# A change to a kernel

A Trainium2 kernel in raw Bass. Each change is traced through the code before it is run; then its result is given, and at the end why.

## The inputs

From the reference program:

~~~python
kernel_name = 'mk_adj_preln_d1_adj_r2_5029d9'
~~~

The reference program's inputs, by name, type and shape:

~~~text
x: float32 [2048, 256]
adj: int32 [2048, 2048]
nodemask: int32 [2048]
L0_gnn_h_target: float32 [2048, 256]
L0_gnn_ln1_scale: float32 [256]
L0_gnn_ln1_bias: float32 [256]
L0_gnn_Wq: float32 [256, 256]
L0_gnn_bq: float32 [256]
L0_gnn_Wk: float32 [256, 256]
L0_gnn_bk: float32 [256]
L0_gnn_Wv: float32 [256, 256]
L0_gnn_bv: float32 [256]
L0_gnn_Wo: float32 [256, 256]
L0_gnn_bo: float32 [256]
L0_gnn_ln2_scale: float32 [256]
L0_gnn_ln2_bias: float32 [256]
L0_gnn_W1: float32 [256, 1024]
L0_gnn_W2: float32 [1024, 256]
~~~

## The kernel

This version passes the check below. Parts that the changes do not touch are left out, as marked.

~~~python
from contextlib import ExitStack
import concourse.bass as bass
from concourse import mybir
F32 = mybir.dt.float32
F16 = mybir.dt.float16
BF16 = mybir.dt.bfloat16
I32 = mybir.dt.int32
ALU = mybir.AluOpType
ACT = mybir.ActivationFunctionType
AX = mybir.AxisListType.X
P = 128
N = 2048
D = 256
H = 8
HD = D // H
F = 4 * D
NT = N // P
DC = D // P
FC = F // P
TB = 512
TT = TB // P
NTB = N // TB
HALF = N // 2
UNITS = NTB * H
STEPS = NT
# ... lines 26 to 45 left out
GROUPS = ("t0", 0, 1, 2, 3)
SHIFT_STEP = 8
CT_AT = {(2, 2): 0, (2, 5): 1}
WO_AT = {(2, 11): 0, (3, 1): 1}
QT_AT = {(3, 5): 0, (3, 11): 1}
TARGET_STEPS = (8, 10, 13, 15)
QP_AT = {(4, 1): 0, (4, 11): 1}
# ... lines 53 to 58 stand in the diff
NORM_STEPS = H // 2
HIGH_AT = [3, 4, 5, 6, 7, 12, 13, 14]
LOW_AT = [4, 5, 6, 7, 13, 14, 15, 21]
DVE_LO = [(10, 14)] + [(4, 9, 14) if u % H == 5 else (2, 6, 10, 14) for u in range(1, UNITS - 2)] + [tuple(range(1, STEPS, 2))] * 2
def head_of(r):
    return r % 2 * TT + r // 2
def aux_job(u, s):
# ... lines 66 to 68 left out
    if k + 1 < NTB and (r, s) in QT_AT:
        return "qT", k + 1, QT_AT[r, s]
    if k + 1 < NTB and (r, s) in QP_AT:
        return "qp", k + 1, QP_AT[r, s]
    if k > 0 and (r, s) in CT_AT:
        return "cT", k - 1, CT_AT[r, s]
    if k > 0 and (r, s) in WO_AT:
        return "wo", k - 1, WO_AT[r, s]
# ... lines 77 to 81 left out
def aux_numbers():
    jobs = [("shift", 0)] + [aux_job(u, s) for u in range(UNITS) for s in range(STEPS) if aux_job(u, s)]
    jobs += [("cT", NTB - 1, c) for c in range(DC)] + [("wo", NTB - 1, i) for i in range(TT // 2)]
    return {job: i for i, job in enumerate(jobs)}
AUX = aux_numbers()
# ... lines 87 to 112 left out
def gnn_kernel(nc, x, adj, nodemask, h_target, ln1_scale, ln1_bias, Wq, bq, Wk, bk, Wv, bv, Wo, bo,
               ln2_scale, ln2_bias, W1, W2, out):
    with ExitStack() as top:
        def sb(name, shape, dt):
            return top.enter_context(nc.sbuf_tensor(name, shape, dt))
        def psum(name, shape, dt=F32):
            return top.enter_context(nc.psum_tensor(name, shape, dt))
        def sem(name):
            return top.enter_context(nc.semaphore(name))
        kT = sb("kT", [P, NTB, H, TB], F16)
        qT = sb("qT", [P, 2, H, TB], F16)
        v_sb = sb("v_sb", [P, NT, H, VS], F16)
        tgt = sb("tgt", [P, NT, D], F32)
        mask_nat = sb("mask_nat", [P, 2, TT, N], BF16)
        nT = sb("nT", [P, NTB, DC, TB], F32)
        w_f16 = sb("w_f16", [P, 4 * DC * F], F16)
        prob = sb("prob", [P, SLOTS, TB], F32)
        prob_lo = sb("prob_lo", [P, SLOTS, TB], F16)
        raw = sb("raw", [P, 2, TT * H * VW], F32)
        adj_in = sb("adj_in", [P, 2, HALF], I32)
        cT = sb("cT", [P, DC, TB], F32)
        nTq = sb("nTq", [P, 2, DC, TB], F32)
# ... lines 135 to 140 stand in the diff
        ident16 = sb("ident16", [P, P], F16)
        ones16 = sb("ones16", [P, P], F16)
        feat_all = sb("feat_all", [P, DC], F32)
        dead_w = sb("dead_w", [P, P], BF16)
        mean_v = sb("mean_v", [P, H, VS], F16)
        shift = sb("shift", [P, TT, SHIFT_ROW + 1], F16)
        half_max = sb("half_max", [P, 2, 2, TT], F32)
# ... lines 148 to 156 stand in the diff
        mv_x = sb("mv_x", [P, NT, 2], F32)
        mv_z = sb("mv_z", [P, NT, 2], F32)
        col_z = sb("col_z", [P, 4, NT], F32)
# ... lines 160 to 164 left out
        col_l = sb("col_l", [P, 2, 2 * TT], F32)
        LN1_G, LN1_B, BK, BQ, BO, BV, LN2_G, LN2_B, RES_B, Q_B = (cols[:, i, :] for i in range(10))
        std_z, rstd_z, neg_z, neg_x = (col_z[:, i, :] for i in range(4))
# ... lines 168 to 173 stand in the diff
        unread = src_flat[:, 2 * TB:(2 + 2 * DC) * TB].bitcast(BF16).rearrange("p (c g t) -> p c g t", c=DC, g=NTB)
# ... lines 175 to 180 stand in the diff
            prob_lo[:, 4 * i:4 * i + 4, :].rearrange("p b t -> p (b t)").bitcast(I32) for i in range(SLOTS // 4)]
        cnorm = q_stage[:, :, :, :].rearrange("p r c t -> p (r c t)").bitcast(F32).rearrange("p (t d) -> p t d", d=D)
        w_f32 = nT[:, :, :, :].rearrange("p g c t -> p (g c t)")
        w1 = w_f32[:, 0:DC * F].rearrange("p (c n) -> p c n", c=DC)
        w2 = w_f32[:, DC * F:DC * F + FC * D].rearrange("p (c n) -> p c n", c=FC)
        w1_hi, w1_lo = (w_f16[:, i * DC * F:(i + 1) * DC * F].rearrange("p (c n) -> p c n", c=DC) for i in range(2))
        w2_hi, w2_lo = (w_f16[:, (2 + i) * DC * F:(3 + i) * DC * F].rearrange("p (c n) -> p c n", c=FC) for i in range(2))
        xin = mask_nat[:, 0, :, :].rearrange("p t s -> p (t s)").bitcast(F32).rearrange("p (t d) -> p t d", d=D)
        rows2 = adj_in[:, :, :].bitcast(F32).rearrange("p b s -> p (b s)")[:, 0:2 * D].rearrange("p (k d) -> p k d", k=2)
# ... lines 190 to 196 stand in the diff
        early = [psum(f"early{i}", [P, HALF]) for i in range(2)]
        score = [psum(f"score{i}", [P, TB]) for i in range(2)]
        ctx = psum("ctx", [P, TB])
        aux = psum("aux", [P, TB])
        ctx_v = ctx[:, 0:TT * VW].rearrange("p (t w) -> p t w", w=VW)
        up = score
        row = [early[1][:, i * TB:i * TB + D] for i in range(2)]
        hp = [early[0][:, c * TB:(c + 1) * TB] for c in range(DC)]
        x_in, tgt_in = [sem(f"x_in{i}") for i in range(NTB)], [sem(f"tgt_in{i}") for i in range(NTB)]
        vec_in, node_in, cols_ready, wk_in, wv_in, wq_in, wo_in = sem("vec_in"), sem("node_in"), sem("cols_ready"), sem("wk_in"), sem("wv_in"), sem("wq_in"), sem("wo_in")
        adj_here = [sem(f"adj_here{i}") for i in range(PAIRS)]
        k_placed, q_placed = [[sem(f"k_placed{c}_{g}") for g in range(TT)] for c in range(NTB)], [sem(f"q_placed{g}") for g in range(TT)]
        ones_placed = sem("ones_placed")
        made, zeroed, wq_scaled = sem("made"), sem("zeroed"), sem("wq_scaled")
        dve_link, act_link, pool_link = sem("dve_link"), sem("act_link"), sem("pool_link")
        node_01, turned, node_ready, bc_ready, bc_done = sem("node_01"), sem("turned"), sem("node_ready"), sem("bc_ready"), sem("bc_done")
        negx_ready, z_done, var_z, std_done, rstd_done = sem("negx_ready"), sem("z_done"), sem("var_z"), sem("std_done"), sem("rstd_done")
        var_t, std_t_done, rstd_t_done = sem("var_t"), sem("std_t_done"), sem("rstd_t_done")
        xh_src, xh_last, xh_tgt = sem("xh_src"), sem("xh_last"), sem("xh_tgt")
        tp_ready, nT_done, nT_masked = sem("tp_ready"), sem("nT_done"), sem("nT_masked")
        kq_ready, kq_hi, kq_lo = sem("kq_ready"), sem("kq_hi"), sem("kq_lo")
        bias_mm, res_b, q_b = sem("bias_mm"), sem("res_b"), sem("q_b")
        v_ready, v_hi, v_lo, v_out, v_lo_pool = sem("v_ready"), sem("v_hi"), sem("v_lo"), sem("v_out"), sem("v_lo_pool")
        mask_dve, mask_pool = sem("mask_dve"), sem("mask_pool")
        early_ready, max_done = sem("early_ready"), sem("max_done")
        shift_ready = sem("shift_ready")
        score_ready, exp_done = sem("score_ready"), sem("exp_done")
        lo_sem = {"dve": sem("lo_dve"), "pool": sem("lo_pool")}
        ctx_done, ctx_out = sem("ctx_done"), sem("ctx_out")
        aux_ready, aux_done = sem("aux_ready"), sem("aux_done")
        feat_done, mean_ready, mean_hi, mean_done = sem("feat_done"), sem("mean_ready"), sem("mean_hi"), sem("mean_done")
# ... lines 228 to 233 stand in the diff
        up_ready, gelu_ready, g_hi_done, g_lo_done = sem("up_ready"), sem("gelu_ready"), sem("g_hi_done"), sem("g_lo_done")
        down_ready, y_done, stored = sem("down_ready"), sem("y_done"), [sem(f"stored{i}") for i in range(4)]
        t1_done, m2_done, r_done = sem("t1_done"), sem("m2_done"), sem("r_done")
# ... lines 237 to 247 left out
        def proj_bank(g, m):
            return early[0][:, m * TB:(m + 1) * TB] if g == 1 else (ctx, aux)[m][:, :]
        def value_bank(i):
            if i < 2:
                return early[1][:, i * TB:(i + 1) * TB]
            return ((ctx, aux) if i in (4, 5) else score)[i % 2][:, :]
# ... lines 254 to 260 left out
        def q_block(k):
            return qT[:, k % 2, :, :]
# ... lines 263 to 273 left out
        with nc.Block() as block:
            @block.sync
            def _(sp):
# ... lines 277 to 286 left out
                def place(dst, stage, g, part, r, done):
                    sp.dma_start(dst[r * HD:(r + 1) * HD, 2 * g:2 * g + 2, :].rearrange("p h t -> p (h t)"),
                                 stage[g * HD:(g + 1) * HD, part, :, :].rearrange("p m t -> p (m t)")).then_inc(done, 16)
                def place_q(k, groups):
                    for g in groups:
                        for r, part in enumerate((0, 1, 0)):
# ... lines 293 to 302 left out
                sp.dma_start(node_i[:, :], nodemask.rearrange("(t p) -> t p", p=P)).then_inc(node_in, 16)
                for i, v in enumerate((ln1_scale, ln1_bias, bk, bq, bo, bv, ln2_scale, ln2_bias)):
                    sp.dma_start(vec_r[DC * i:DC * (i + 1), :], v.rearrange("(c p) -> c p", p=P)).then_inc(vec_in, 16)
                sp.dma_start(wo[:, :, :], Wo.rearrange("(c p) n -> p c n", p=P)).then_inc(wo_in, 16)
                sp.dma_start(src[:, TT:2 * TT, :], rows(x, 1)).then_inc(x_in[1], 16)
                sp.dma_start(wq[:, :, :], Wq.rearrange("(c p) n -> p c n", p=P)).then_inc(wq_in, 16)
# ... lines 309 to 343 left out
                sp.wait_ge(v_ready, NT // 2)
                sp.wait_ge(feat_done, DC)
                for i, (dst, w) in enumerate(((w1, W1), (w2, W2))):
                    sp.dma_start(dst, w.rearrange("(c p) n -> p c n", p=P)).then_inc(w_in[i], 16)
                for u in range(UNITS):
                    k, r = divmod(u, H)
                    if k + 1 < NTB:
# ... lines 351 to 353 left out
                        if r == 4:
                            sp.wait_ge(aux_done, AUX["qp", k + 1, 1] + 1)
# ... lines 356 to 362 left out
                for n in range(NT):
                    sp.wait_ge(y_done, n + 1)
                    sp.dma_start(out[n * P:(n + 1) * P, :], yout[:, n % 4, :]).then_inc(stored[n % 4], 16)
                for i in range(4):
                    sp.wait_ge(stored[i], NT // 4 * 16)
            @block.tensor
            def _(pe):
                def mm(dst, w, m, start, stop, **more):
                    return nc.tensor.matmul(dst, w, m, start=start, stop=stop, **more)
                def turn_rows(g):
                    what = GROUPS[g]
                    if what == "t0":
                        pe.wait_ge(xh_tgt, TT)
                    else:
                        pe.wait_ge(*((xh_src, TT * (what + 1)) if what < NTB - 1 else (xh_last, TT)))
                    for c in range(DC):
                        if g > 0:
                            pe.wait_ge(nT_done, DC * (g - 1) + c + 1)
                        for t in range(TT):
                            tile = tgt[:, t, c * P:(c + 1) * P] if what == "t0" else src[:, what * TT + t, c * P:(c + 1) * P]
                            last = nc.tensor.transpose(score[c][:, t * P:(t + 1) * P], tile, ident32[:, :])
                        last.then_inc(tp_ready, 1)
                def project(g):
                    what = GROUPS[g]
                    if what == "t0":
                        pe.wait_ge(wq_scaled, 1)
                        pe.wait_ge(nT_done, DC)
                    else:
                        pe.wait_ge(wk_in, 16)
                        pe.wait_ge(nT_masked, DC * (what + 1))
                    if g == 1:
                        pe.wait_ge(bc_done, 1)
                    for m in range(DC):
                        if g == 0 and m == 1:
                            pe.wait_ge(q_b, 1)
                        if g > 1:
# ... lines 399 to 405 stand in the diff
                    bank = value_bank(i)
                    if i == 0:
                        pe.wait_ge(bc_done, 2)
                        pe.wait_ge(wv_in, 16)
                    elif i in (2, 3):
                        pe.wait_ge(nT_done, DC * (len(GROUPS) - 1) + i - 1)
# ... lines 412 to 415 left out
                    for two in range(2):
                        n = 2 * i + two
                        for c in range(DC):
                            last = mm(bank[:, two * D:(two + 1) * D], nT[:, n // TT, c, n % TT * P:(n % TT + 1) * P],
                                      wkv[:, 1, c, :], c == 0, c == DC - 1)
                    last.then_inc(v_ready, 1)
                def early_scores(e, i):
# ... lines 423 to 437 left out
                    last = mm(early[e % 2][:, i * TB:(i + 1) * TB], q_block(k)[0:ROWS, h, t * P:(t + 1) * P],
# ... lines 439 to 441 left out
                def scores(n):
                    u, m = divmod(n, STEPS)
                    k, h = divmod(u, H)
                    if m == 0:
                        pe.wait_ge(aux_done, AUX["shift", u] + 1)
# ... lines 447 to 454 left out
                    for t in range(TT):
                        mm(score[n % 2][:, t * P:(t + 1) * P], mask_nat[:, k % 2, t, m * P:(m + 1) * P], nidentb[:, :],
                           t == 0, False, skip_group_check=True)
                    last = mm(score[n % 2][:, :], kT[0:ROWS + 1, m // TT, h, m % TT * P:(m % TT + 1) * P],
                              q_block(k)[0:ROWS + 1, h, :], False, True, skip_group_check=True)
                    last.then_inc(score_ready, 1)
                def context(n):
                    u, m = divmod(n, STEPS)
                    if m == 0:
                        if u == 0:
                            pe.wait_ge(mean_done, 2)
                            value_read(pe, V_DVE - 1)
                            pe.wait_ge(v_lo_pool, NT // 2 - V_DVE)
# ... lines 468 to 472 left out
                    if m == STEPS - 1:
                        mm(ctx_v, dead_w[:, :], mean_v[:, head_of(u % H), 0:VW].unsqueeze(1).to_broadcast([P, TT, VW]), False, False,
                           skip_group_check=True)
                    v_h = v_sb[:, m, head_of(u % H), 0:VW]
                    for t in range(TT):
                        part = slice(t * P, (t + 1) * P)
                        mm(ctx_v[:, t, :], prob_hi(n % SLOTS)[:, part], v_h, m == 0 and t == 0, False, skip_group_check=True)
                        last = mm(ctx_v[:, t, :], prob_lo[:, n % SLOTS, part], v_h, False, m == STEPS - 1, skip_group_check=True)
                    last.then_inc(ctx_done, 1)
                def aux_free(job):
                    if AUX[job] > 0:
                        pe.wait_ge(aux_done, AUX[job])
                def shift_row(u):
# ... lines 486 to 489 left out
                    for t in range(TT):
                        last = mm(aux[0:SHIFT_ROW + 1, t * P:(t + 1) * P], shift[:, t, :], ident16[:, :], True, True)
                    last.then_inc(aux_ready, 1)
                def mean_values():
                    pe.wait_ge(feat_done, DC)
                    value_read(pe, 4)
                    for c in range(DC):
                        last = mm(ctx[:, 0:D], feat_all[:, c:c + 1].to_broadcast([P, P]), wkv[:, 1, c, :], c == 0, c == DC - 1)
                    last.then_inc(mean_ready, 1)
                def turn_context(k, c):
                    pe.wait_ge(cn_done, TT * (k + 1))
                    aux_free(("cT", k, c))
                    for t in range(TT):
                        last = nc.tensor.transpose(aux[:, t * P:(t + 1) * P], cnorm[:, t, c * P:(c + 1) * P], ident32[:, :])
                    last.then_inc(aux_ready, 1)
# ... lines 505 to 516 stand in the diff
                    pe.wait_ge(xh_tgt, TT * (k + 1))
                    aux_free(("qT", k, c))
                    for t in range(TT):
                        last = nc.tensor.transpose(aux[:, t * P:(t + 1) * P], tgt[:, k * TT + t, c * P:(c + 1) * P], ident32[:, :])
                    last.then_inc(aux_ready, 1)
# ... lines 522 to 528 stand in the diff
                    pe.wait_ge(x2_done, TT * (k + 1))
                    for t in range(TT):
                        last = nc.tensor.transpose(bank[:, t * P:(t + 1) * P], tgt[:, k * TT + t, c * P:(c + 1) * P], ident32[:, :])
                    return last
                pe.wait_ge(made, 3)
                pe.wait_ge(vec_in, PAIRS * 16)
                nc.tensor.transpose(ctx[:, 0:NT], vec_r[:, :], ident32[0:NT, 0:NT]).then_inc(turned, 1)
                pe.wait_ge(node_01, 1)
                nc.tensor.transpose(aux[:, 0:NT], node_r[:, :], ident32[0:NT, 0:NT]).then_inc(turned, 1)
                pe.wait_ge(node_ready, 1)
                for n in range(NT):
                    bank = early[n // PAIRS]
                    last = mm(bank[:, n % PAIRS * P:(n % PAIRS + 1) * P], node_b[:, n:n + 1].to_broadcast([P, P]), identb[:, :],
# ... lines 542 to 545 left out
                for m in range(DC):
                    for c in range(DC):
                        last = mm(ctx[:, m * WIDE:(m + 1) * WIDE], wo[:, c, m * P:(m + 1) * P], BV[:, c:c + 1].to_broadcast([P, WIDE]), c == 0, c == DC - 1)
                last.then_inc(bias_mm, 1)
                for i in range(UNREAD):
                    mm(score[1][:, 0:P], identb[:, :], identb[:, :], True, True)
# ... lines 552 to 554 left out
                for m in range(DC):
                    for c in range(DC):
                        last = mm(aux[:, m * WIDE:(m + 1) * WIDE], wq[:, c, m * P:(m + 1) * P], BO[:, c:c + 1].to_broadcast([P, WIDE]), c == 0, c == DC - 1)
# ... lines 558 to 563 left out
                for i in range(UNREAD_LATER):
                    mm(early[1][:, TB:TB + P], identb[:, :], identb[:, :], True, True)
# ... lines 566 to 574 left out
                for e in range(2, RAMP + 2):
# ... lines 576 to 579 left out
                    if e < NT // 2:
# ... lines 581 to 587 left out
                for u in range(UNITS):
                    k, r = divmod(u, H)
                    for s in range(STEPS):
# ... lines 591 to 608 left out
                        else:
                            if (r, s) in HT_AT:
                                aux_free(("hT", 0, HT_AT[r, s]))
                                turn_normed(0, HT_AT[r, s], aux).then_inc(aux_ready, 1)
# ... lines 613 to 633 left out
                def down_products(k):
# ... lines 635 to 637 left out
                    for t in range(TT):
# ... lines 639 to 641 left out
                        part = slice(t * P, (t + 1) * P)
                        terms = [(a, w, f) for f in range(FC) for a, w in ((g_hi, w2_hi), (g_hi, w2_lo), (g_lo, w2_hi))]
                        for i, (a, w, f) in enumerate(terms):
                            last = mm(row[t % 2], a[:, k % 2, f, part], w[:, f, :], i == 0, i == len(terms) - 1)
# ... lines 646 to 675 left out
            def _(act):
# ... lines 677 to 681 left out
                def affine(dst, tile, scale, bias):
                    return nc.scalar.activation(dst, tile, ACT.Identity, bias=bias, scale=scale)
                def last_sources():
                    act.wait_ge(rstd_done, NTB)
                    for n in range((NTB - 1) * TT, NT):
                        affine(src[:, n, :], src[:, n, :], rstd_z[:, n:n + 1], neg_z[:, n:n + 1]).then_inc(xh_last, 1)
                def rectify(c):
                    act.wait_ge(negx_ready, c + 1)
                    for t in range(TT):
                        n = c * TT + t
                        nc.scalar.activation(src[:, n, :], src[:, n, :], ACT.Relu, bias=neg_x[:, n:n + 1]).then_inc(z_done, 1)
                def deviation(c):
                    act.wait_ge(var_z, c + 1)
                    part = slice(c * TT, (c + 1) * TT)
                    nc.scalar.activation(std_z[:, part], std_z[:, part], ACT.Sqrt).then_inc(std_done, 1)
                def target_deviation(k):
                    act.wait_ge(var_t, TT * (k + 1))
                    part = slice(k * TT, (k + 1) * TT)
                    nc.scalar.activation(rstd_t[:, part], mv_t[:, part, 1], ACT.Sqrt, bias=eps_c).then_inc(std_t_done, 1)
                def features(g):
                    what = GROUPS[g]
# ... lines 703 to 709 stand in the diff
                        affine(dst, score[c][:, :], LN1_G[:, c:c + 1], bias[:, c:c + 1]).then_inc(nT_done, 1)
                def high_parts(g):
                    what = GROUPS[g]
                    for m in range(DC):
                        act.wait_ge(kq_ready, DC * g + m + 1)
                        if what == "t0":
                            act.wait_ge(q_b, 1)
                            dst, bias = q_stage[:, 0, m, :], Q_B
                        else:
                            dst, bias = k_stage[:, what, 0, m, :], BK
                        nc.scalar.activation(dst, proj_bank(g, m), ACT.Identity, bias=bias[:, m:m + 1]).then_inc(kq_hi, 1)
                def feature_sum(c):
                    act.wait_ge(nT_masked, DC * NTB)
                    nc.scalar.activation(unread[:, c, :, :], nT[:, :, c, :], ACT.Copy, accum_out=feat_all[:, c:c + 1]).then_inc(feat_done, 1)
                def high_values(i):
                    act.wait_ge(v_ready, i + 1)
                    if i >= V_DVE:
                        if i >= V_DVE + 2:
                            act.wait_ge(v_lo_pool, i - V_DVE - 1)
                        nc.scalar.activation(v_full[:, i % 2, :], value_bank(i), ACT.Copy).then_inc(v_out, 1)
                        act.wait_ge(v_out, i - V_DVE + 1)
                    bank = (value_bank(i) if i < V_DVE else v_full[:, i % 2, :]).rearrange("p (t h d) -> p t h d", t=2, h=H)
                    nc.scalar.activation(v_sb[:, 2 * i:2 * i + 2, :, 0:HD], bank, ACT.Copy).then_inc(v_hi, 1)
# ... lines 733 to 740 left out
                def job_here(*job):
                    act.wait_ge(aux_ready, AUX[job] + 1)
                def negated(u):
                    act.wait_ge(max_done, (u + 1) * PAIRS)
                    if u > 0:
                        act.wait_ge(aux_ready, AUX["shift", u - 1] + 1)
                    else:
                        act.wait_ge(zeroed, 2)
                    nc.scalar.activation(shift[:, :, SHIFT_ROW], half_max[:, u % 2, 1, :], ACT.Copy, scale=-1.0).then_inc(
                        shift_ready, 1)
                def row_out(u):
                    job_here("shift", u)
                    nc.scalar.activation(q_block(u // H)[SHIFT_ROW:SHIFT_ROW + 1, u % H, :], aux[SHIFT_ROW:SHIFT_ROW + 1, :],
                                         ACT.Copy).then_inc(aux_done, 1)
                def context_out(u):
                    act.wait_ge(ctx_done, (u + 1) * STEPS)
                    nc.scalar.activation(raw_of(u // H)[:, :, head_of(u % H), :], ctx_v, ACT.Copy).then_inc(ctx_out, 1)
                def mean_high():
                    act.wait_ge(mean_ready, 1)
                    nc.scalar.activation(mean_v[:, :, 0:HD], ctx[:, 0:D].rearrange("p (h d) -> p h d", h=H), ACT.Copy,
                                         scale=MEAN_W).then_inc(mean_hi, 1)
                def context_norm(k, t, part):
                    if t == 0 and part == 0:
# ... lines 764 to 766 left out
                    if part == 0:
                        act.wait_ge(csum_done, TT * k + t + 1)
                    for h in (2 * part, 2 * part + 1):
                        last = nc.scalar.activation(cnorm[:, t, h * HD:(h + 1) * HD], raw_of(k)[:, t, h, 0:HD], ACT.Copy,
                                                    scale=rden[:, t * H + h:t * H + h + 1])
                    if part == NORM_STEPS - 1:
# ... lines 773 to 779 stand in the diff
                                         ACT.Copy).then_inc(aux_done, 1)
                def row_deviation(k, width):
                    act.wait_ge(var_l, k + 1)
                    nc.scalar.activation(rstd_l[:, 0:width], mv_l[:, 0:width, 1], ACT.Sqrt, bias=eps_c).then_inc(std_l, 1)
                def second_norm(k, t):
                    act.wait_ge(rstd_l_done, k + 1)
                    tile = tgt[:, k * TT + t, :]
                    affine(tile, tile, rstd_l[:, t:t + 1], neg_l[:, t:t + 1]).then_inc(x2_done, 1)
                def target_norm(k, t):
                    if k < 3:
                        act.wait_ge(rstd_t_done, k + 1)
                        scale, bias, i = rstd_t, neg_t, k * TT + t
                    else:
                        act.wait_ge(rstd_l_done, 1)
                        scale, bias, i = rstd_l, neg_l, TT + t
                    tile = tgt[:, k * TT + t, :]
# ... lines 796 to 802 stand in the diff
                def weight_high(i):
                    act.wait_ge(w_in[i // 4], 16)
                    w, hi, j = (w1, w1_hi, i) if i < 4 else (w2, w2_hi, i - 4)
                    flat = [a.rearrange("p c n -> p (c n)")[:, j * TB:(j + 1) * TB] for a in (hi, w)]
                    nc.scalar.activation(flat[0], flat[1], ACT.Copy).then_inc(w_hi, 1)
                def normed_high(k, c, bank):
# ... lines 809 to 812 left out
                    read, count = (h_done, DC * (k - 1) + c + 1) if k > 0 else (aux_done, AUX["hT", 0, c] + 1)
                    affine(h_full[:, c, :], bank, LN2_G[:, c:c + 1], LN2_B[:, c:c + 1]).then_inc(read, 1)
                    act.wait_ge(read, count)
                    nc.scalar.activation(h_bufs[k % 2][:, 0, c, :], h_full[:, c, :], ACT.Copy).then_inc(h_hi, 1)
# ... lines 817 to 820 left out
                for i in range(2):
                    act.wait_ge(bc_ready, i + 1)
                    nc.scalar.activation(node_bc[:, i * HALF:(i + 1) * HALF], early[i][:, :], ACT.Copy).then_inc(bc_done, 1)
# ... lines 824 to 849 left out
                for i in range(5, NT // 2):
# ... lines 851 to 856 left out
                for u in range(UNITS):
                    k, r = divmod(u, H)
                    for s in range(STEPS):
# ... lines 860 to 865 left out
                        if job == ("shift", u + 1):
                            negated(u + 1)
                        if aux_job(u, s - 1) == ("shift", u + 1):
                            row_out(u + 1)
# ... lines 870 to 875 stand in the diff
                            if r == 2 and s in TARGET_STEPS:
                                target_norm(k + 1, TARGET_STEPS.index(s))
                            if (r, s - 1) in QT_AT:
                                query_features(k + 1, QT_AT[r, s - 1])
# ... lines 880 to 884 left out
                        if k > 0:
                            for part in range(NORM_STEPS):
                                if (r, s - part) in NORM_AT:
                                    context_norm(k - 1, NORM_AT.index((r, s - part)), part)
                            if (r, s - 1) in CT_AT:
                                context_T(k - 1, CT_AT[r, s - 1])
# ... lines 891 to 894 left out
                            if r == 5 and s in (2, 4, 7, 11):
                                second_norm(k - 1, (2, 4, 7, 11).index(s))
                        if k == NTB - 1:
                            if (r, s - 1) in HT_AT:
                                job_here("hT", 0, HT_AT[r, s - 1])
                                normed_high(0, HT_AT[r, s - 1], aux[:, :])
                context_out(UNITS - 1)
                def gelus(k, f):
# ... lines 903 to 910 left out
                    nc.scalar.activation(g_hi[:, k % 2, f, :], gelu[:, f % 2, :], ACT.Copy).then_inc(g_hi_done, 1)
# ... lines 912 to 937 left out
            def _(dve):
# ... lines 939 to 943 left out
                def row_stats(dst, mv, tile, n):
                    link(nc.vector.bn_stats(dst[:, n, :], tile))
                    return nc.vector.bn_aggr(mv[:, n, :], dst[:, n, :])
                def stats_of(dst, mv, tile, first):
                    for t in range(TT):
                        last = nc.vector.bn_stats(dst[:, first + t, :], tile(t))
                    link(last)
                    for t in range(TT):
                        last = nc.vector.bn_aggr(mv[:, first + t, :], dst[:, first + t, :])
# ... lines 953 to 956 left out
                def target_norm(k):
                    part = slice(k * TT, (k + 1) * TT)
                    dve.wait_ge(std_t_done, k + 1)
                    link(nc.vector.reciprocal(rstd_t[:, part], rstd_t[:, part]))
                    nc.vector.scalar_tensor_tensor(out=neg_t[:, part], in0=mv_t[:, part, 0], scalar=-1.0, in1=rstd_t[:, part],
                                                   op0=ALU.mult, op1=ALU.mult).then_inc(rstd_t_done, 1)
                def first_stats(c):
                    dve.wait_ge(x_in[c], 16)
                    part = slice(c * TT, (c + 1) * TT)
                    link(stats_of(st_x, mv_x, lambda t: src[:, c * TT + t, :], c * TT))
                    nc.vector.tensor_scalar(neg_x[:, part], mv_x[:, part, 0], -1.0, None, ALU.mult).then_inc(negx_ready, 1)
                def second_stats(c):
                    part = slice(c * TT, (c + 1) * TT)
                    nc.vector.tensor_scalar(std_z[:, part], mv_x[:, part, 1], EPS, EPS * EPS, ALU.mult, ALU.add)
                    dve.wait_ge(z_done, TT * (c + 1))
                    link(stats_of(st_x, mv_z, lambda t: src[:, c * TT + t, :], c * TT))
                    nc.vector.tensor_tensor(std_z[:, part], mv_z[:, part, 1], std_z[:, part], ALU.add).then_inc(var_z, 1)
                def second_scale(c):
                    part = slice(c * TT, (c + 1) * TT)
                    dve.wait_ge(std_done, c + 1)
                    link(nc.vector.reciprocal(rstd_z[:, part], std_z[:, part]))
                    nc.vector.scalar_tensor_tensor(out=neg_z[:, part], in0=mv_z[:, part, 0], scalar=-1.0, in1=rstd_z[:, part],
                                                   op0=ALU.mult, op1=ALU.mult).then_inc(rstd_done, 1)
                def low_parts(g):
                    what = GROUPS[g]
                    for m in range(DC):
                        dve.wait_ge(kq_hi, DC * g + m + 1)
                        bias = Q_B if what == "t0" else BK
                        hi, lo = ((q_stage[:, i, m, :] if what == "t0" else k_stage[:, what, i, m, :]) for i in range(2))
                        nc.vector.scalar_tensor_tensor(out=lo, in0=proj_bank(g, m), scalar=bias[:, m:m + 1], in1=hi,
                                                       op0=ALU.add, op1=ALU.subtract).then_inc(kq_lo, 1)
                def low_values(i):
                    dve.wait_ge(v_hi, i + 1)
                    bank = value_bank(i).rearrange("p (t h d) -> p t h d", t=2, h=H)
                    tiles = slice(2 * i, 2 * i + 2)
                    nc.vector.tensor_tensor(v_sb[:, tiles, :, HD:2 * HD], bank, v_sb[:, tiles, :, 0:HD],
                                            ALU.subtract).then_inc(v_lo, 1)
                def mean_low():
                    dve.wait_ge(mean_hi, 1)
# ... lines 996 to 1001 stand in the diff
                    if k > 0 and i == 0:
                        masks_free(dve, k)
                    nc.vector.tensor_scalar(mask_half(k, i), adj_home(k, i), 0.0, BIG, ALU.is_equal, ALU.mult).then_inc(mask_dve, 1)
                def maxima(e):
# ... lines 1006 to 1013 left out
                    nc.vector.tensor_tensor_reduce(out=early[e % 2][:, :], in0=early[e % 2][:, :],
                                                   in1=mask_nat[:, k % 2, t, half * HALF:(half + 1) * HALF], scale=1.0,
                                                   scalar=half_max[:, u % 2, 0, t:t + 1] if half else -SHIFT_MAX,
                                                   op0=ALU.subtract, op1=ALU.max,
                                                   accum_out=half_max[:, u % 2, half, t:t + 1]).then_inc(max_done, 1)
                def low_part(n):
                    dve.wait_ge(exp_done, n + 1)
                    nc.vector.tensor_tensor(prob_lo[:, n % SLOTS, :], prob[:, n % SLOTS, :], prob_hi(n % SLOTS),
                                            ALU.subtract).then_inc(lo_sem["dve"], 1)
                def query_low(k, m):
                    dve.wait_ge(q_hi, DC * (k - 1) + m + 1)
                    nc.vector.scalar_tensor_tensor(out=q_stage[:, 1, m, :], in0=aux[:, :], scalar=Q_B[:, m:m + 1],
                                                   in1=q_stage[:, 0, m, :], op0=ALU.add, op1=ALU.subtract).then_inc(aux_done, 1)
# ... lines 1027 to 1038 left out
                def lead_stats(k, t, last):
                    if t == 0:
                        dve.wait_ge(aux_done, AUX["wo", k, 1] + 1)
# ... lines 1042 to 1054 left out
                def normed_low(k, c):
                    dve.wait_ge(h_hi, DC * k + c + 1)
                    nc.vector.tensor_tensor(h_bufs[k % 2][:, 1, c, :], h_full[:, c, :], h_bufs[k % 2][:, 0, c, :],
                                            ALU.subtract).then_inc(h_lo, 1)
                dve.wait_ge(node_in, 16)
                nc.vector.tensor_scalar(node_r[:, :], node_i[:, :], 1.0, None, ALU.is_equal).then_inc(node_01, 1)
                first_stats(0)
                dve.wait_ge(turned, 2)
                nc.vector.tensor_copy(cols[:, 0:PAIRS, :].rearrange("p v c -> p (v c)"), ctx[:, 0:NT])
                nc.vector.tensor_copy(node_f[:, :], aux[:, 0:NT])
                nc.vector.tensor_copy(node_b[:, :], aux[:, 0:NT]).then_inc(node_ready, 1)
# ... lines 1066 to 1071 left out
                nc.vector.tensor_tensor(RES_B, BO, LN1_B, ALU.add).then_inc(res_b, 1)
                dve.wait_ge(wq_in, 16)
                nc.vector.tensor_scalar(wq[:, :, :], wq[:, :, :], INV_SQRT_HD, None, ALU.mult).then_inc(wq_scaled, 1)
                first_stats(1)
                dve.wait_ge(bias_mm, 2)
                nc.vector.scalar_tensor_tensor(out=Q_B, in0=BQ, scalar=INV_SQRT_HD, in1=wide(aux), op0=ALU.mult,
                                               op1=ALU.subtract).then_inc(q_b, 1)
# ... lines 1079 to 1109 left out
                for u in range(UNITS):
                    k, r = divmod(u, H)
                    for j in range(PAIRS):
                        for s in (2 * j - 1, 2 * j):
                            if k == NTB - 1 and (r, s - 2) in HT_AT:
# ... lines 1115 to 1120 stand in the diff
                            maxima(e)
                        if u == 0 and j == 3:
                            target_stats(2)
                        if u == 1 and j in (4, 5):
# ... lines 1125 to 1130 stand in the diff
                            if r == 2 and j < TT and k == 1:
                                next_stats(NTB - 1, j)
                            if r == 3 and 3 <= j < 3 + TT:
                                lead_stats(k - 1, j - 3, j == 2 + TT)
                            if r == 4 and j == 2:
                                lead_scale(k - 1, lead_width(k - 1))
                def gelu_low(k, f):
                    dve.wait_ge(g_hi_done, FC * k + f + 1)
                    nc.vector.tensor_tensor(g_lo[:, k % 2, f, :], gelu[:, f % 2, :], g_hi[:, k % 2, f, :],
                                            ALU.subtract).then_inc(g_lo_done, 1)
# ... lines 1141 to 1163 left out
                for f in range(FC):
                    gelu_low(0, f)
                    if f < TT:
# ... lines 1167 to 1172 stand in the diff
                    if f == 3:
                        shifted_rows(1)
                block_low(2)
                for t in range(TT):
# ... lines 1177 to 1192 left out
            def _(pool):
# ... lines 1194 to 1198 left out
                def low_part(n):
                    pool.wait_ge(exp_done, n + 1)
                    nc.gpsimd.tensor_tensor(prob_lo[:, n % SLOTS, :], prob[:, n % SLOTS, :], prob_hi(n % SLOTS),
                                            ALU.subtract).then_inc(lo_sem["pool"], 1)
                def affine(tile, scale, bias):
                    return nc.gpsimd.tensor_scalar(tile, tile, scale, bias, ALU.mult, ALU.add)
                def source_norm(c):
                    pool.wait_ge(rstd_done, c + 1)
                    for t in range(TT):
                        n = c * TT + t
                        affine(src[:, n, :], rstd_z[:, n:n + 1], neg_z[:, n:n + 1]).then_inc(xh_src, 1)
                def target_norm(t):
                    pool.wait_ge(rstd_t_done, 1)
                    affine(tgt[:, t, :], rstd_t[:, t:t + 1], neg_t[:, t:t + 1]).then_inc(xh_tgt, 1)
                def drop_sources(c):
                    for d in range(DC):
                        pool.wait_ge(nT_done, DC * (c + 1) + d + 1)
                        nc.gpsimd.tensor_tensor(nT[:, c, d, :], nT[:, c, d, :], node_bc[:, c * TB:(c + 1) * TB],
# ... lines 1217 to 1220 left out
                def low_values(i):
                    pool.wait_ge(v_hi, i + 1)
                    full = v_full[:, i % 2, :].rearrange("p (t h d) -> p t h d", t=2, h=H)
                    tiles = slice(2 * i, 2 * i + 2)
                    nc.gpsimd.tensor_tensor(v_sb[:, tiles, :, HD:2 * HD], full, v_sb[:, tiles, :, 0:HD], ALU.subtract).then_inc(v_lo_pool, 1)
# ... lines 1226 to 1228 left out
                    nc.gpsimd.tensor_tensor(r[:, :, 0:HD], r[:, :, 0:HD], r[:, :, HD:2 * HD], ALU.add).then_inc(csum_done, 1)
                def weight_low(i):
                    pool.wait_ge(w_hi, i + 1)
# ... lines 1232 to 1237 stand in the diff
                    last = nc.gpsimd.memset(m[:, :], 0.0)
                link(last)
                for m, one in ((identb, 1.0), (ident32, 1.0), (nidentb, -1.0), (ident16, 1.0)):
# ... lines 1241 to 1260 left out
                for i in range(V_DVE, NT // 2):
                    low_values(i)
                for u in range(UNITS):
                    k, r = divmod(u, H)
                    for m in range(STEPS):
                        if m not in DVE_LO[u]:
# ... lines 1267 to 1272 stand in the diff
                    context_sum(NTB - 1, t)
                pool.wait_ge(rows_in, 32)
                for k in range(NTB):
                    if k == 0:
                        pool.wait_ge(aux_ready, AUX["hT", 0, 1] + 1)
# ... lines 1278 to 1290 left out
def kernel(**inputs):
# ... lines 1292 to 1301 left out
    out = nc.dram_tensor("out_y", (N, D), mb.dt.from_np(np.dtype("float32")), kind="ExternalOutput").ap()
# ... lines 1303 to 1305 left out
~~~

## The check

Each version is built for the chip and then run in the instruction-level simulator with its race detector on. The run must end, and the outputs must be finite and agree with the reference within bounds. A version can fail by a data race, a semaphore race, a deadlock, NaN or inf, wrong values, a read of memory that it has not written, or a refusal by the build. The simulator fills memory that was never written with NaN and refuses most reads of bytes that still belong to an earlier tile.

## Change 1, to the kernel above

~~~diff
--- before.py
+++ after.py
@@ -53,6 +53,9 @@
 HT_AT = {(5, 1): 0, (5, 4): 1}
 MASK_DVE = [(1, 0), (2, 3), (2, 6), (3, 2), (3, 7), (4, 3), (4, 7), (5, 3)]
 LOAD_AT = [0, 0, 1, 2, 2, 3, 4, 4]
+T_HIGH = {0: [(1, 1), (1, 2)], 1: [(3, 8), (3, 14)]}
+T_LOW = {0: [(1, 2), (1, 3)], 1: [(5, 1), (5, 5)]}
+WO_UNIT = 2
 FIRST_DVE = 6
 SUM_AT = [(0, 3), (0, 11), (1, 5), (1, 11)]
 NORM_AT = [(0, 7), (1, 1), (1, 7), (1, 12)]
@@ -135,6 +138,7 @@
         q_stage = sb("q_stage", [P, 2, DC, TB], F16)
         wq = sb("wq", [P, DC, D], F32)
         wo = sb("wo", [P, DC, D], F32)
+        wo_parts = sb("wo_parts", [P, 2, DC, D], F16)
         ident32 = sb("ident32", [P, P], F32)
         identb = sb("identb", [P, P], BF16)
         nidentb = sb("nidentb", [P, P], BF16)
@@ -148,9 +152,6 @@
         rden = sb("rden", [P, TT * H], F32)
         node_f = sb("node_f", [P, NT], F32)
         node_b = sb("node_b", [P, NT], BF16)
-        node_i = sb("node_i", [NT, P], I32)
-        node_r = sb("node_r", [NT, P], F32)
-        vec_r = sb("vec_r", [NT, P], F32)
         cols = sb("cols", [P, 10, DC], F32)
         big = sb("big", [P, 3], F32)
         st_x = sb("st_x", [P, NT, 6], F32)
@@ -168,6 +169,9 @@
         rstd_t, neg_t = col_t[:, 0, :], col_t[:, 1, :]
         rstd_l, neg_l = col_l[:, 0, :], col_l[:, 1, :]
         big_c, eps_c, warm_c = (big[:, i:i + 1] for i in range(3))
+        node_r, vec_r, node_rows = (q_stage[0:NT, :, :, :].rearrange("p r c t -> p (r c t)").bitcast(F32)[:, i * P:(i + 1) * P]
+                                    for i in range(3))
+        node_i = node_rows.bitcast(I32)
         src = raw[:, :, :].rearrange("p k c -> p (k c)")[:, 0:NT * D].rearrange("p (t d) -> p t d", d=D)
         src_flat = raw[:, :, :].rearrange("p k c -> p (k c)")
         v_full = src_flat[:, 0:2 * TB].rearrange("p (b t) -> p b t", b=2)
@@ -175,6 +179,10 @@
         k_stage = mask_nat[:, 1, :, :].rearrange("p t s -> p (t s)").bitcast(F16).rearrange(
             "p (b r c t) -> p b r c t", b=NTB, r=2, c=DC)
         node_bc = qT[:, 1, 0:4, :].rearrange("p h t -> p (h t)").bitcast(BF16)
+        t_full = [nTq[:, 1, :, :], cT[:, :, :], cT[:, :, :], cT[:, :, :]]
+        t_parts = [nTq[:, i, :, :].rearrange("p c t -> p (c t)").bitcast(F16).rearrange("p (r c t) -> p r c t", r=2, c=DC)
+                   for i in range(2)]
+        c_parts = cT[:, :, :].rearrange("p c t -> p (c t)").bitcast(F16).rearrange("p (r c t) -> p r c t", r=2, c=DC)
         wkv = cT[:, :, :].rearrange("p c t -> p (c t)").rearrange("p (k c d) -> p k c d", k=2, c=DC)
         adj0 = [adj_in[:, i, :] for i in range(2)] + [
             prob[:, 2 * i:2 * i + 2, :].bitcast(I32).rearrange("p b t -> p (b t)") for i in range(SLOTS // 2)] + [
@@ -190,7 +198,7 @@
         yout = adj_in[:, :, :].bitcast(F32).rearrange("p b s -> p (b s)")[:, 2 * D:6 * D].rearrange("p (k d) -> p k d", k=4)
         g_hi, g_lo = (kT[:, 2 * i:2 * i + 2, :, :].rearrange("p c h t -> p (c h t)").rearrange("p (b f t) -> p b f t", b=2, f=FC)
                       for i in range(2))
-        h_bufs = [nTq[:, 0, :, :].rearrange("p c t -> p (c t)").bitcast(F16).rearrange("p (r c t) -> p r c t", r=2, c=DC),
+        h_bufs = [t_parts[0],
                   qT[:, 0, 0:4, :].rearrange("p h t -> p (h t)").rearrange("p (r c t) -> p r c t", r=2, c=DC)]
         h_full = nT[:, 0, :, :]
         gelu = qT[:, 0, 4:8, :].rearrange("p h t -> p (h t)").bitcast(F32).rearrange("p (b t) -> p b t", b=2)
@@ -228,6 +236,7 @@
         den_done, csum_done, cn_done = sem("den_done"), sem("csum_done"), sem("cn_done")
         var_l, std_l, rstd_l_done, x2_done = sem("var_l"), sem("std_l"), sem("rstd_l_done"), sem("x2_done")
         q_hi = sem("q_hi")
+        t_hi, t_lo, c_hi, wo_hi, wo_lo = sem("t_hi"), sem("t_lo"), sem("c_hi"), sem("wo_hi"), sem("wo_lo")
         w_in, w_hi, w_lo = [sem(f"w_in{i}") for i in range(2)], sem("w_hi"), sem("w_lo")
         rows_in, xin_in = sem("rows_in"), sem("xin_in")
         hp_ready, h_done, h_hi, h_lo = sem("hp_ready"), sem("h_done"), sem("h_hi"), sem("h_lo")
@@ -399,7 +408,7 @@
                             pe.wait_ge(kq_lo, DC * (0 if g == 2 else g - 1) + m + 1)
                         for c in range(DC):
                             w = wq[:, c, m * P:(m + 1) * P] if what == "t0" else wkv[:, 0, c, m * P:(m + 1) * P]
-                            r = nTq[:, 0, c, :] if what == "t0" else nT[:, what, c, :]
+                            r = t_full[0][:, c, :] if what == "t0" else nT[:, what, c, :]
                             last = mm(proj_bank(g, m), w, r, c == 0, c == DC - 1)
                         last.then_inc(kq_ready, 1)
                 def values(i):
@@ -505,12 +514,18 @@
                 def out_row(k, t):
                     if t % 2 == 0:
                         aux_free(("wo", k, t // 2))
+                    if t == 0:
+                        pe.wait_ge(wo_lo, 1)
+                        pe.wait_ge(t_lo, DC * (k + 1))
                     dst = aux[:, t % 2 * D:(t % 2 + 1) * D]
+                    part = slice(t * P, (t + 1) * P)
                     for c in range(DC):
-                        mm(dst, cT[:, c, t * P:(t + 1) * P], wo[:, c, :], c == 0, False, skip_group_check=True)
+                        for a, w in ((0, 0), (0, 1), (1, 0)):
+                            mm(dst, c_parts[:, a, c, part], wo_parts[:, w, c, :], c == a == w == 0, False, skip_group_check=True)
                     for c in range(DC):
-                        last = mm(dst[:, c * P:(c + 1) * P], nTq[:, k % 2, c, t * P:(t + 1) * P], ident32[:, :], False,
-                                  c == DC - 1, skip_group_check=True)
+                        for a in range(2):
+                            last = mm(dst[:, c * P:(c + 1) * P], t_parts[k % 2][:, a, c, part], ident16[:, :], False,
+                                      c == DC - 1 and a == 1, skip_group_check=True)
                     if t % 2 == 1:
                         last.then_inc(aux_ready, 1)
                 def turn_targets(k, c):
@@ -522,7 +537,7 @@
                 def queries(k, m, c):
                     if c == 0:
                         aux_free(("qp", k, m))
-                    last = mm(aux[:, :], wq[:, c, m * P:(m + 1) * P], nTq[:, k % 2, c, :], c == 0, c == DC - 1)
+                    last = mm(aux[:, :], wq[:, c, m * P:(m + 1) * P], t_full[k][:, c, :], c == 0, c == DC - 1)
                     if c == DC - 1:
                         last.then_inc(aux_ready, 1)
                 def turn_normed(k, c, bank):
@@ -703,7 +718,7 @@
                     for c in range(DC):
                         act.wait_ge(tp_ready, DC * g + c + 1)
                         if what == "t0":
-                            dst, bias = nTq[:, 0, c, :], RES_B
+                            dst, bias = t_full[0][:, c, :], RES_B
                             act.wait_ge(res_b, 1)
                         else:
                             dst, bias = nT[:, what, c, :], LN1_B
@@ -773,7 +788,9 @@
                         last.then_inc(cn_done, 1)
                 def context_T(k, c):
                     job_here("cT", k, c)
-                    nc.scalar.activation(cT[:, c, :], aux[:, :], ACT.Copy).then_inc(aux_done, 1)
+                    if c == 0 and k + 1 < NTB:
+                        act.wait_ge(t_lo, DC * (k + 2))
+                    nc.scalar.activation(c_parts[:, 0, c, :], aux[:, :], ACT.Copy).then_inc(c_hi, 1)
                 def rows_out(k, i):
                     job_here("wo", k, i)
                     nc.scalar.activation(tgt[:, k * TT + 2 * i:k * TT + 2 * i + 2, :].rearrange("p t d -> p (t d)"), aux[:, :],
@@ -796,7 +813,15 @@
                     affine(tile, tile, scale[:, i:i + 1], bias[:, i:i + 1]).then_inc(xh_tgt, 1)
                 def query_features(k, c):
                     job_here("qT", k, c)
-                    affine(nTq[:, k % 2, c, :], aux[:, :], LN1_G[:, c:c + 1], RES_B[:, c:c + 1]).then_inc(aux_done, 1)
+                    affine(t_full[k][:, c, :], aux[:, :], LN1_G[:, c:c + 1], RES_B[:, c:c + 1]).then_inc(aux_done, 1)
+                def feature_high(k, c):
+                    if c == 0:
+                        act.wait_ge(*((t_lo, DC) if k == 1 else (nT_done, DC)))
+                        if k > 1:
+                            act.wait_ge(aux_ready, AUX["wo", k - 2, 1] + 1)
+                    nc.scalar.activation(t_parts[k % 2][:, 0, c, :], t_full[k][:, c, :], ACT.Copy).then_inc(t_hi, 1)
+                def output_high():
+                    nc.scalar.activation(wo_parts[:, 0, :, :], wo[:, :, :], ACT.Copy).then_inc(wo_hi, 1)
                 def query_high(k, m):
                     job_here("qp", k, m)
                     nc.scalar.activation(q_stage[:, 0, m, :], aux[:, :], ACT.Identity, bias=Q_B[:, m:m + 1]).then_inc(q_hi, 1)
@@ -870,6 +895,12 @@
                         if u == 1 and s == 3:
                             for b in (1, 2):
                                 target_deviation(b)
+                        if k == 0 and (r, s) in T_HIGH[0]:
+                            feature_high(0, T_HIGH[0].index((r, s)))
+                        if k + 1 < NTB and (r, s) in T_HIGH[1]:
+                            feature_high(k + 1, T_HIGH[1].index((r, s)))
+                        if u == WO_UNIT and s == 6:
+                            output_high()
                         if s == 6 and u in HIGH_AT:
                             weight_high(HIGH_AT.index(u))
                         if k + 1 < NTB:
@@ -996,6 +1027,13 @@
                     nc.vector.scalar_tensor_tensor(out=mean_v[:, :, HD:2 * HD], in0=ctx[:, 0:D].rearrange("p (h d) -> p h d", h=H),
                                                    scalar=MEAN_W, in1=mean_v[:, :, 0:HD], op0=ALU.mult,
                                                    op1=ALU.subtract).then_inc(mean_done, 1)
+                def feature_low(k, c):
+                    dve.wait_ge(t_hi, DC * k + c + 1)
+                    parts = t_parts[k % 2]
+                    nc.vector.tensor_tensor(parts[:, 1, c, :], t_full[k][:, c, :], parts[:, 0, c, :], ALU.subtract).then_inc(t_lo, 1)
+                def context_low(k, c):
+                    dve.wait_ge(c_hi, DC * k + c + 1)
+                    nc.vector.tensor_tensor(c_parts[:, 1, c, :], aux[:, :], c_parts[:, 0, c, :], ALU.subtract).then_inc(aux_done, 1)
                 def make_mask(k, i):
                     slot, use = adj_use(k, i)
                     dve.wait_ge(adj_here[slot], 16 * use)
@@ -1115,6 +1153,8 @@
                                 normed_low(0, HT_AT[r, s - 2])
                             if k + 1 < NTB and (r, s - 3) in QP_AT:
                                 query_low(k + 1, QP_AT[r, s - 3])
+                            if k > 0 and (r, s - 1) in CT_AT:
+                                context_low(k - 1, CT_AT[r, s - 1])
                         for n in lo_here(u, j):
                             low_part(n)
                         for e in pairs_at(u, j):
@@ -1125,6 +1165,10 @@
                             target_norm(j - 3)
                         if k + 1 < NTB and (r, j) in MASK_DVE:
                             make_mask(k + 1, MASK_DVE.index((r, j)))
+                        if k == 0 and (r, j) in T_LOW[0]:
+                            feature_low(0, T_LOW[0].index((r, j)))
+                        if k + 1 < NTB and (r, j) in T_LOW[1]:
+                            feature_low(k + 1, T_LOW[1].index((r, j)))
                         if k > 0:
                             if r == 0 and j == 1:
                                 denominators(k - 1)
@@ -1167,6 +1211,8 @@
                         context_norm(NTB - 1, f)
                     if f == 5:
                         block_low(1)
+                    if f in (6, 7):
+                        context_low(NTB - 1, f - 6)
                 shifted_rows(0)
                 for f in range(FC):
                     gelu_low(1, f)
@@ -1232,6 +1278,9 @@
                     lo, w, hi = (a.rearrange("p c n -> p (c n)")[:, i % 4 * TB:(i % 4 + 1) * TB]
                                  for a in ((w1_lo, w1, w1_hi) if i < 4 else (w2_lo, w2, w2_hi)))
                     nc.gpsimd.tensor_tensor(lo, w, hi, ALU.subtract).then_inc(w_lo, 1)
+                def output_low():
+                    pool.wait_ge(wo_hi, 1)
+                    nc.gpsimd.tensor_tensor(wo_parts[:, 1, :, :], wo[:, :, :], wo_parts[:, 0, :, :], ALU.subtract).then_inc(wo_lo, 1)
                 nc.gpsimd.memset(ones16[:, :], 1.0).then_inc(made, 1)
                 nc.gpsimd.memset(dead_w[:, :], DEAD_W).then_inc(made, 1)
                 for m in (ident32, identb, nidentb, ident16):
@@ -1267,6 +1316,8 @@
                             low_part(u * STEPS + m)
                         if k > 0 and (r, m) in SUM_AT:
                             context_sum(k - 1, SUM_AT.index((r, m)))
+                        if m == 12 and u == WO_UNIT:
+                            output_low()
                         if m == 12 and u in LOW_AT:
                             weight_low(LOW_AT.index(u))
                 for t in range(TT):
~~~

### Trace

1. Hunks in order.
 - Constants `T_HIGH`, `T_LOW`, `WO_UNIT`: schedule slots.
 - `wo_parts` [P,2,2,256] F16 (2048 B per partition) is added. `node_i`, `node_r`, `vec_r` (512 B each) become views of `q_stage`.
 - `t_full` is `nTq[:,1]` for block 0 and `cT` for blocks 1 to 3. `t_parts[i]` is `nTq[:,i]` as fp16 high and low; `c_parts` is the same view of `cT`. `h_bufs[0]` is now `t_parts[0]`, the same bytes.
 - New semaphores `t_hi`, `t_lo`, `c_hi`, `wo_hi`, `wo_lo`.
 - PE: `project`, `out_row` and `queries` change operands; `out_row` gains two waits.
 - ACT: `features`, `context_T` and `query_features` move; `feature_high` and `output_high` are new.
 - DVE: `feature_low` and `context_low` are new; `context_low` now raises `aux_done` for the cT jobs. Pool: `output_low` is new.

2. Do the views in `q_stage` fit and live long enough? `q_stage` is 2·2·512·2 = 4096 B per partition, and the three views take the first 1536 B of partitions 0 to 15. `vec_r` gets 8 vectors × 2 rows = 16 rows. The next writer among the printed lines is `high_parts`, after `kq_ready`. PE raises that after its transposes of `vec_r` and `node_r`, and the latter waited for `node_01`, so the DVE read of `node_i` is behind it too. Closed. Space grows by 2048 − 1536 = 512 B; some allocations are left out, so no total can be formed.

3. Can the move of block 0 to `nTq[:,1]` collide? ACT writes it in `features`, and PE reads it in `project("t0")` after `nT_done` 2. `feature_high(0,c)` at unit 1, s=1 and 2, writes `t_parts[0]`, other bytes. `feature_low(0,c)` waits for `t_hi` 1 and 2 at j=2 and 3. `feature_high(1,0)` overwrites `nTq[:,1]` after `act.wait_ge(t_lo, 2)`, and PE's read was reported by `kq_ready`. Ordered.

4. Reuse of `t_parts`: `feature_high(2,0)` in block 1 at (3,8) overwrites `nTq[:,0]`, last read by `out_row(0,3)` at (3,2). The line `act.wait_ge(aux_ready, AUX["wo", k - 2, 1] + 1)` names that job. For k=3 it names wo(1,1), the last reader of `nTq[:,1]`. `normed_high(0,·)` comes at (5,2) of block 3, after wo(2,1) at (3,1).

5. `cT` as `wkv`: `query_features(1,0)` at unit 3, s=6, overwrites it. ACT has already waited for all eight `v_ready` in `high_values` and for `mean_ready` in `mean_high`. PE's reads are behind ACT.

6. `cT` as `t_full[k+1]`, then as `c_parts`. `queries` read at r=4, and ACT waits for their `aux_ready` in `query_high`. `feature_low(k+1,·)` reads at (5,1) and (5,5). `context_T(k,0)` in the next block waits for `t_lo` ≥ 2(k+2), which is 4 for k=0: features 0 and 1 both done. In the other direction, `out_row(k,3)` ends at (3,2), PE turns qT at (3,5) later on its queue, and `job_here("qT", …)` puts ACT's write behind it. Closed both ways.

7. `context_low`: ACT reads `aux` and raises `c_hi`; DVE waits for `c_hi` 2k+c+1, reads `aux`, then raises `aux_done`. The two reads of the bank do not overlap, and PE's next aux job waits through `aux_free`. Each job still raises `aux_done` once. DVE meets it at s=3 (j=2) and s=6 (j=3), after ACT's step for the same job. In the tail it waits for `c_hi` 7 and 8 at f=6 and 7; the tail's PE and ACT order is left out, so no cycle can be shown.

8. `out_row` arithmetic: `c == a == w == 0` is true for the first product alone. The start clears bits of the whole bank on t=1, but half t=0 is finished by then and its data stays. Three fp16 products plus an identity of high and low restore near-fp32 precision. `wo_lo` 1 comes from unit 2, m=12, long before unit 10. All operands are fp16 in SBUF. `output_low` on Pool touches only SBUF.

9. Same-engine read after write in `feature_high`. For k ≥ 1 ACT writes `t_full[k][:, c, :]` in `affine(t_full[k][:, c, :], aux[:, :], …).then_inc(aux_done, 1)` and reads those bytes in `nc.scalar.activation(t_parts[k % 2][:, 0, c, :], t_full[k][:, c, :], …)`. Which wait covers the write? For c=0, k=1 it is `t_lo` 2, raised in unit 1. For k>1 it is `nT_done` 2 (old) and wo(k−2,1), from (3,1). For c=1 there is none. None names `aux_done` for qT.

10. Does something between close it? The write for c=0 is at s=6, the read at s=8; for c=1 at 12 and 14. With two score banks, the score product for step 14 needs the exponential of step 12 to be done. If the exponential is issued at the top of its step (those lines are left out), that comes before the affine, so the wait for score 14 proves nothing about the affine. `negated` at s=6, ahead of the write, waits on `max_done` and the previous shift job. `row_out` at s=9, whose job needs qT's `aux_done`, comes after the first read, and no printed aux job falls between 12 and 14.

11. Does queue order suffice? The Trainium skill's Vector engine page says that the drain between operations does not make a same-engine read after write safe, names a ScalarE case read stale, and says that one intervening DVE operation removed the DVE case. For ScalarE at a distance of two steps it does not say. The kernel itself waits in this situation: `normed_high` writes `h_full`, raises `aux_done` or `h_done`, then runs `act.wait_ge(read, count)`; `high_values` waits on its own `v_out`. `feature_high(0,·)` waits on ACT's own `nT_done`. Only blocks 1 to 3 lack the counterpart.

12. Weighing. The buffer reuse, counts and PSUM order all close on printed waits. The unclosed place is ACT's read of `cT` after its own write in `feature_high`, first met in unit 3. A detector that needs a semaphore between write and read reports it there; values would probably still be right, given the work between. The left-out exponential lines and the tail keep a pass possible. The forecast is a data race on `cT`.

Verdict before the run: it fails with a data race (chance of passing: 45 in 100).

### Result

The version failed with a data race.

~~~text
RaceCondition: Single-core race (core 0)
READ(cT) without proper synchronization with prior op WRITE(cT) which is Activation instruction #148, but this READ is only synchronized with Activation instructions through #145.
Prior Instruction I-10582 : ACT Activation wait:S[aux_ready]>=5 out=[dt.float32@cT_set:[[1024, 128], [1, 512]]] in=[dt.float32@aux_set:[[512, 128], [1, 512]], dt.float32@cols_set+16:[[20, 128], [1, 1]], dt.float32@cols_set:[[20, 128], [1, 1]], 0] func=ActivationFunctionType.Identity  update:S[aux_done]++1
Current Instruction I-10590 : ACT Activation wait:S[t_lo]>=2 out=[dt.float16@nTq_set+2048:[[4096, 128], [1, 512]]] in=[dt.float32@cT_set:[[1024, 128], [1, 512]], 0, 1, 0] func=ActivationFunctionType.Copy  update:S[t_hi]++1
~~~

## Trying a fix

Step 9 found this. Activation #148 is the write to `cT` in `query_features(1, 0)`; I-10590 is `feature_high(1, 0)`, whose `t_lo` 2 leaves coverage at #145. The repair waits for each qT job's `aux_done`, for both columns and blocks 1 to 3.

~~~diff
--- before.py
+++ after.py
@@ -820,4 +820,6 @@
                         if k > 1:
                             act.wait_ge(aux_ready, AUX["wo", k - 2, 1] + 1)
+                    if k > 0:
+                        act.wait_ge(aux_done, AUX["qT", k, c] + 1)
                     nc.scalar.activation(t_parts[k % 2][:, 0, c, :], t_full[k][:, c, :], ACT.Copy).then_inc(t_hi, 1)
                 def output_high():
~~~

The count `AUX["qT", k, c] + 1` includes the increment of the write being read, and ACT issued that write two steps earlier, so no cycle arises. Later `aux_done` increments follow through `aux_free`, so they cannot race the count. DVE inherits the order through `t_hi`. No space is added. The remaining risk is a fault hidden so far, chiefly the tail order around `context_low(NTB - 1, f - 6)`, which rests on left-out lines. Chance of passing: 84 in 100.

The patched version passed the check.

The pass confirms that the added wait closes the reported pair and that no later fault shows, the tail included; the patched version was not run on a chip. It cures the fault: the count is that of the write being read, and no part of the change is given up. ACT gives up only running on past its own unfinished write. The failing run stopped at column 0 of block 1, so column 1 and blocks 2 and 3 were not tested alone.

## Why change 1 failed

The message bears out the deciding rule: for the detector, an engine's place in its own queue does not order a read after its write; a wait ordered after the write's completion, or an explicit drain, must.

Before the change `query_features` wrote `nTq`, and ACT did not read those features back. PE read them in `queries` and `out_row`, behind `aux_free`.

The Trainium skill's Vector engine page says that order on one engine does not make a read after write safe, with stale reads measured between consecutive instructions. Here other ACT work lies between, so harm on a chip is unclear.

The trace in hindsight. The forecast was right, and step 9 decided it: it asked which wait covers ACT's write to `cT` and found none that names the qT job's `aux_done`.

Step 10 rested on the left-out exponential lines; the message settles its doubt for column 0. Step 7's left-out tail and step 2's unformed space total are settled by the pass of the patched version, which leaves both unchanged. Whether the distance of two steps in step 11 is enough on a chip stays open.

To carry over. When a change makes an engine read back a buffer which that same engine wrote, check that a wait ordered after that write's completion, or an explicit drain, stands before the read. The wait may count the write's own increment or reach it through another engine. A wait for the earlier readers of the buffer being overwritten does not cover it unless it is also ordered after that write.
